# A change to a kernel

A Trainium2 kernel in raw Bass. Each change is traced through the code before it is run; then its result is given, and at the end why.

## The inputs

From the reference program:

~~~python
kernel_name = 'mk_xattn_seq_d1_seqx_r2_aae670'
_drawn_inputs = setup_inputs
def setup_inputs(seed: int=0):
    np.random.seed(seed)
    _w = jnp.asarray
    def _rec_inputs():
        import jax
        import jax.numpy as jnp
        _rk = jax.random.key(seed)
        x = -0.000125 + 0.9999 * jax.random.normal(jax.random.fold_in(_rk, 1), (8, 100, 1024), jnp.float32)
        _lenS = 100 - jax.random.randint(jax.random.fold_in(_rk, 7), (8,), 0, max(1, 100 // 4) + 1, jnp.int32)
        _lenS2 = 722 - jax.random.randint(jax.random.fold_in(_rk, 8), (8,), 0, max(1, 722 // 4) + 1, jnp.int32)
        _ctx_1024P = jax.random.normal(jax.random.fold_in(_rk, 11), (8, 16, 512), jnp.float32)
        _ctx_1024c = jax.random.dirichlet(jax.random.fold_in(_rk, 511), 0.3 * jnp.ones((16,), jnp.float32), (8, 722))
        _ctx_1024t = jnp.einsum('bsk,bkd->bsd', _ctx_1024c, _ctx_1024P)
        _ctx_1024t = _ctx_1024t * jax.lax.rsqrt(jnp.mean(jnp.square(_ctx_1024t)) + 1e-12) * 0.953939
        ctx_1024 = 4.13588e-05 + 0.999923 * (_ctx_1024t + 0.3 * jax.random.normal(jax.random.fold_in(_rk, 611), (8, 722, 512), jnp.float32))
        return (x, ctx_1024)
    x, ctx_1024 = _rec_inputs()
    def _L0_xattn_setup():
        import jax, jax.numpy as jnp
        import numpy as np
        EPS = 1e-06
        def _rmsnorm(x, w):
            var = jnp.mean(jnp.square(x), axis=-1, keepdims=True)
            return x * jax.lax.rsqrt(var + EPS) * w
        key = jax.random.key(seed)
        ks = jax.random.split(key, 6)
        B, N, M = (4, 2048, 1024)
        d_model, memory_dim = (1024, 512)
        hidden_states = jax.random.normal(ks[0], (B, N, d_model), dtype=jnp.float32)
        memory = jax.random.normal(ks[1], (B, M, memory_dim), dtype=jnp.float32)
        W_mem = jax.random.normal(ks[2], (d_model, memory_dim), dtype=jnp.float32) / np.sqrt(memory_dim)
        W_gate = jax.random.normal(ks[3], (d_model, 2 * d_model), dtype=jnp.float32) / np.sqrt(2 * d_model)
        b_gate = jax.random.normal(ks[4], (d_model,), dtype=jnp.float32) * 0.01
        norm_w = jnp.ones((d_model,), dtype=jnp.float32)
        return {'hidden_states': hidden_states, 'memory': memory, 'W_mem': W_mem, 'W_gate': W_gate, 'b_gate': b_gate, 'norm_w': norm_w}
    _L0_xattn_all = _L0_xattn_setup()
    _L0_xattn_in = {k: v for k, v in _L0_xattn_all.items() if k in ('W_mem', 'W_gate', 'b_gate', 'norm_w')}
    del _L0_xattn_all
    return {'x': x, 'ctx_1024': ctx_1024, 'L0_xattn_W_mem': _L0_xattn_in['W_mem'], 'L0_xattn_W_gate': _L0_xattn_in['W_gate'], 'L0_xattn_b_gate': _L0_xattn_in['b_gate'], 'L0_xattn_norm_w': _L0_xattn_in['norm_w']}
def setup_inputs(seed=0):
    import zlib
    import numpy as np
    out = dict(_drawn_inputs(seed))
    spreads = {'L0_xattn_norm_w': (1.0, 0.2)}
    factors = {'L0_xattn_b_gate': 50.344}
    for name, (base, spread) in spreads.items():
        noise = np.random.default_rng([zlib.crc32(name.encode()), seed]).standard_normal(out[name].shape)
        drawn = base * np.exp(spread * noise) if base else spread * noise
        out[name] = jnp.asarray(drawn.astype(out[name].dtype))
    for name, factor in factors.items():
        out[name] = (out[name] * factor).astype(out[name].dtype)
    return out
~~~

## The kernel

This version passes the check below. Parts that the changes do not touch are left out, as marked.

~~~python
from contextlib import ExitStack
import concourse.bass as bass
from concourse import mybir
B, N, D = 8, 100, 1024
M, C = 722, 512
P = 128
R = B * N
H = R // 2
KD, KC = D // P, C // P
MT = M // P
ML = M - MT * P
MH = M // 2
BANK = 512
WB = KD * P
EPS = 1e-6
WARM_UP = 34
FIRST, CHUNK = 416, 128
ROWS2, LATE = (R - FIRST) // CHUNK, R - CHUNK
FC = FIRST // 4
TURN = ((0, 1), (2, 3), (5, 4))
J_MEM = 0
J_GX = J_MEM + KD // 2
J_MC = J_GX + KD
J_G2 = J_MC + KD // 2
STEPS = [(0, 0, FIRST), (1, 0, FIRST), (0, FIRST, R)] + [(t, 0, FIRST) for t in range(2, KD)] \
    + [(t, FIRST, R) for t in range(1, KD - 1)] + [(KD - 1, FIRST, LATE), (KD - 1, LATE, R)]
LAST = len(STEPS) - 1
END0 = STEPS.index((KD - 1, 0, FIRST))
W_HOME = (2, 6, 0, 3, 4, 5, 1, 2)
SPLIT_AT = {n: n + 2 for n in range(KD - 2)}
def build(nc, xT, ctxT, ctxN, w_mem, w_gate_x, w_mem_t, w_gate_mc, b_gate, norm_w, outT, out_rows):
    F32, F32R = mybir.dt.float32, mybir.dt.float32r
    ALU, ACT, AX = mybir.AluOpType, mybir.ActivationFunctionType, mybir.AxisListType
    top = ExitStack()
    with top:
        def sb(scope, name, shape, dt=F32):
            return scope.enter_context(nc.sbuf_tensor(name, shape, dt))
        def sem(name):
            return top.enter_context(nc.semaphore(name))
# ... lines 40 to 43 left out
        acc = sb(top, "acc", [P, KD, R])
# ... lines 45 to 47 left out
        ident = sb(top, "ident", [P, P])
        bias_t = sb(top, "bias_t", [P, KD])
        norm_t = sb(top, "norm_t", [P, KD])
# ... lines 51 to 64 left out
            pt_hi = sb(attn, "pt_hi", [P, MT + 1, N], F32R)
            pt_lo = sb(attn, "pt_lo", [P, MT + 1, N], F32R)
            pc = sb(attn, "pc", [N, C])
        mc = sb(top, "mc", [P, KD, R])
        x_again = sb(top, "x_again", [P, KD, R])
        gate = sb(top, "gate", [P, 2, BANK])
        square = sb(top, "square", [P, 2, BANK])
        square_sum = sb(top, "square_sum", [P, R])
        mean_w = sb(top, "mean_w", [P, 1])
        ones = sb(top, "ones", [P, P])
        minus_half = sb(top, "minus_half", [P, 4])
        rms = sb(top, "rms", [FC, 4])
        rms_late = sb(top, "rms_late", [CHUNK, ROWS2])
        rms_diag = sb(top, "rms_diag", [FC, 4, FC])
        w_hi.append(sb(top, "w_hi2", [P, WB], F32R))
        w_lo.append(sb(top, "w_lo2", [P, WB], F32R))
        q_flat = [a.rearrange("p k r -> p (k r)") for a in (q_hi, q_lo)]
        for i in range(3):
            w_hi.append(q_flat[0][:, i * WB:(i + 1) * WB])
            w_lo.append(q_flat[1][:, i * WB:(i + 1) * WB])
        w_hi.append(sb(top, "w_hi3", [P, WB], F32R))
        w_lo.append(sb(top, "w_lo3", [P, WB], F32R))
        row_out = x_again.rearrange("p k r -> p (k r)")[0:CHUNK, 0:ROWS2 * D]
        ps = top.enter_context(nc.psum_tensor("ps", [P, 8 * BANK], F32))
        def bank(i, cols, rows=P, at=0):
            return ps[0:rows, i * BANK + at:i * BANK + at + cols]
        scores = ps[0:N, 0:2 * (BANK + 1)].rearrange("p (h m) -> p h m", h=2)[:, :, 0:MH]
        GXB, PTB, PTB5, PCB = 2, 4, 5, 6
        G2B, RIB = 4, 3
        def late_mean(i, n=1):
            return bank(6, n, CHUNK, 8 + i) if i < ROWS2 - 1 else bank(7, n, CHUNK, BANK - 1)
        def gate_bank(n):
            r0, r1 = STEPS[n][1:]
            return bank(G2B + n % 2, r1 - r0)
        x_in = [sem(f"x_in{k}") for k in range(KD)]
        x_second_in, second_hi_done, second_lo_done = sem("x_second_in"), sem("second_hi_done"), sem("second_lo_done")
        x_first_in, w_first_in = sem("x_first_in"), [sem(f"w_first_in{i}") for i in range(2)]
        w_in = [sem(f"w_in{s}") for s in range(2)]
        ct_in = [sem(f"ct_in{s}") for s in range(2)]
        cn_in = [sem(f"cn_in{s}") for s in range(2)]
        const_in = sem("const_in")
        xa_in = sem("xa_in")
        stored = sem("stored")
# ... lines 108 to 123 left out
        gate_made = sem("gate_made")
# ... lines 125 to 132 left out
        mc_saved = sem("mc_saved")
        gate_summed, seeded = sem("gate_summed"), sem("seeded")
        gate_done = sem("gate_done")
        gated, fused = sem("gated"), sem("fused")
        squared, weighted = sem("squared"), sem("weighted")
        summed = sem("summed")
        mean_copied = sem("mean_copied")
        rooted, late_rooted = sem("rooted"), sem("late_rooted")
        diag_done = sem("diag_done")
        inv_made = sem("inv_made")
        mean_w_set = sem("mean_w_set")
        late_mean_made = sem("late_mean_made")
        late_squared = sem("late_squared")
        turned = sem("turned")
        out_done = sem("out_done")
        row_left, row_right = sem("row_left"), sem("row_right")
        ct_rows = ctxT.rearrange("b c m -> (b c) m")
        cn_rows = ctxN.rearrange("b m c -> (b m) c")
        wgx_rows = w_gate_x.rearrange("t p n -> (t p) n")
        out_v = outT.rearrange("(k p) r -> p k r", p=P)
        block = top.enter_context(nc.Block())
        @block.sync
        def _(sp):
            def load_x(k):
                sp.dma_start(acc[:, k, :], xT[k * P:(k + 1) * P, :]).then_inc(x_in[k], 16)
            def load_w(j, src, slot):
                if not isinstance(j, int) or j >= 2:
                    sp.wait_ge(w_lo_done, j - 1)
                sp.dma_start(w_stage[:, slot, :], src).then_inc(w_in[slot], 16)
            def load_ctxT(b, first=False):
                for s in range(2):
                    if not first:
                        sp.wait_ge(ct_lo_done, 2 * b - 1 + s)
                    sp.dma_start(ct_stage[:, 2 * s:2 * s + 2, :],
                                 ct_rows[bass.ds(b * C + s * 2 * P, 2 * P), :]
                                 .rearrange("(k p) m -> p k m", p=P)).then_inc(ct_in[s], 16)
            def load_ctx(b, first=False):
                if not first:
                    sp.wait_ge(cn_lo_done, 2 * b - 1)
                sp.dma_start(cn_stage[:, 0:3, :], cn_rows[bass.ds(b * M, 3 * P), :]
                             .rearrange("(t p) c -> p t c", p=P)).then_inc(cn_in[0], 16)
                if not first:
                    sp.wait_ge(cn_lo_done, 2 * b)
                sp.dma_start(cn_stage[:, 3:MT, :], cn_rows[bass.ds(b * M + 3 * P, (MT - 3) * P), :]
                             .rearrange("(t p) c -> p t c", p=P)).then_inc(cn_in[1], 16)
                sp.dma_start(cn_stage[0:ML, MT, :],
                             cn_rows[bass.ds(b * M + MT * P, ML), :]).then_inc(cn_in[1], 16)
            sp.dma_start(acc[:, 0, 0:H], xT[0:P, 0:H]).then_inc(x_first_in, 16)
            for i in range(2):
                cols = slice(i * C // 2, (i + 1) * C // 2)
                sp.dma_start(w_stage[:, 0, cols], w_mem[0][:, cols]).then_inc(w_first_in[i], 16)
            sp.dma_start(acc[:, 0, H:R], xT[0:P, H:R]).then_inc(x_in[0], 16)
            sp.dma_start(w_stage[:, 0, C:WB], w_mem[0][:, C:WB]).then_inc(w_in[0], 16)
            sp.dma_start(acc[:, 1, 0:H], xT[P:2 * P, 0:H]).then_inc(x_second_in, 16)
            sp.dma_start(acc[:, 1, H:R], xT[P:2 * P, H:R]).then_inc(x_in[1], 16)
            load_x(2)
            load_w(1, w_mem[1], 1)
# ... lines 190 to 197 left out
            load_ctx(0, first=True)
            sp.dma_start(bias_t[:, :], b_gate).then_inc(const_in, 16)
            sp.dma_start(norm_t[:, :], norm_w).then_inc(const_in, 16)
            load_w(J_GX, w_gate_x[0], 0)
            load_w(J_GX + 1, w_gate_x[1], 1)
            def ahead(b, slot):
                load_w(J_GX + 2 + b, wgx_rows[bass.ds((b + 2) * P, P), :], slot)
                load_ctxT(b + 1)
                load_ctx(b + 1)
# ... lines 207 to 210 left out
            load_ctx(B - 1)
            load_w(J_MC + 1, w_mem_t[1], 1)
            load_w(J_MC + 2, w_mem_t[2], 0)
            load_w(J_MC + 3, w_mem_t[3], 1)
            load_w(J_G2, w_gate_mc[0], 0)
            sp.wait_ge(mc_made, 1)
            sp.dma_start(x_again[:, :, :], xT.rearrange("(k p) r -> p k r", p=P)).then_inc(xa_in, 16)
            for t in range(1, KD):
                load_w(J_G2 + t, w_gate_mc[t], t % 2)
            for k in range(0, KD, 2):
                sp.wait_ge(out_done, k + 2)
                sp.dma_start(out_v[:, k:k + 2, :], acc[:, k:k + 2, 0:FIRST]).then_inc(stored, 16)
            for i in range(ROWS2):
                sp.wait_ge(row_left, i + 1)
                sp.wait_ge(row_right, i + 1)
                sp.dma_start(out_rows[i * CHUNK:(i + 1) * CHUNK, :],
                             row_out[:, i * D:(i + 1) * D]).then_inc(stored, 16)
            sp.wait_ge(stored, 16 * (KD // 2 + ROWS2))
        @block.tensor
        def _(pe):
            def three(outs, weight, stream, first, last, onto=False):
                (wh, wl), done = weight, None
                for wgt, part in ((wh, 0), (wh, 1), (wl, 0)):
                    for h, o in enumerate(outs):
                        done = nc.tensor.matmul(o, wgt, stream[h][part],
                                                start=first and wgt is wh and part == 0,
                                                stop=last and wgt is wl, skip_group_check=onto)
                return done
            def w_tile(slot, i):
                return w_hi[slot][:, i * P:(i + 1) * P], w_lo[slot][:, i * P:(i + 1) * P]
            def halves(hi, lo, k):
                return [(hi[:, k, h * H:(h + 1) * H], lo[:, k, h * H:(h + 1) * H]) for h in range(2)]
# ... lines 243 to 295 left out
            def gate_x(slot, k0, k1):
                for k in range(k0, k1):
                    last = three([bank(GXB, H), bank(GXB + 1, H)], w_tile(slot, k),
                                 halves(act_hi, act_lo, k), k == 0, k == KD - 1)
                return last
            def step(b, slot, cuts):
                def fill(i):
                    if cuts[i] < cuts[i + 1]:
                        last = gate_x(slot, cuts[i], cuts[i + 1])
                        if cuts[i + 1] == KD:
                            last.then_inc(w_used, 1)
# ... lines 307 to 350 left out
            def mc_block(q, slot, free, first_tile=0):
                pe.wait_ge(w_lo_done, J_MC + 1 + q)
                for u in range(first_tile, 2):
                    if free:
                        pe.wait_ge(mc_saved, 2 * q + u - 1)
                    for k in range(KC):
                        done = three([bank(2 * u, H), bank(2 * u + 1, H)], w_tile(slot, u * KC + k),
                                     halves(q_hi, q_lo, k), k == 0, k == KC - 1)
                    done.then_inc(mc_made, 1)
            pe.wait_ge(w_lo_done, J_MC + 1)
            for h in range(2):
                pe.wait_ge(at_lo_done, B // 2 if h == 0 else B)
                for k in range(KC):
                    done = three([bank(h, H)], w_tile(0, k), [halves(q_hi, q_lo, k)[h]], k == 0, k == KC - 1)
# ... lines 365 to 369 left out
            mc_block(3, 1, True)
            def gate_mc(n, after=None, work=None):
                t, r0, r1 = STEPS[n]
                pe.wait_ge(w_lo_done, J_G2 + 1 + t)
                if n >= 2:
                    pe.wait_ge(seeded, n - 1)
                for k in range(KD):
                    if n == 0:
                        pe.wait_ge(mc_lo_done, k + 1)
                    done = three([gate_bank(n)], w_tile(W_HOME[t], k), [(act_hi[:, k, r0:r1], act_lo[:, k, r0:r1])],
                                 k == 0 and n < 2, k == KD - 1, onto=n >= 2)
                    if k == after:
                        work()
                done.then_inc(gate_made, 1)
            def mean_first():
                pe.wait_ge(summed, END0 + 1)
                for i in range(4):
                    done = nc.tensor.matmul(bank(6, 1, FC, i), square_sum[:, i * FC:(i + 1) * FC], mean_w[:, :],
                                            start=True, stop=True)
                done.then_inc(mean_made, 1)
            def inverse():
                pe.wait_ge(diag_done, 4)
                for i in range(4):
                    done = nc.tensor.matmul(bank(RIB, FC, P, i * FC), ones[0:FC, :], rms_diag[:, i, :],
                                            start=True, stop=True)
                done.then_inc(inv_made, 1)
            def late_sums(i):
                at = FIRST + i * CHUNK
                return square_sum[:, at:at + CHUNK]
            def turn(i, t0, t1):
                at = FIRST + i * CHUNK
                for t in range(t0, t1):
                    done = nc.tensor.transpose(bank(TURN[i][t // 4], P, CHUNK, t % 4 * P), acc[:, t, at:at + CHUNK],
                                               ident[:, :])
                return done
            for n in range(END0 + 2):
                gate_mc(n)
            gate_mc(END0 + 2, 4, mean_first)
            gate_mc(END0 + 3, 4, inverse)
            for n in range(END0 + 4, LAST + 1):
                gate_mc(n)
            pe.wait_ge(summed, LAST)
            for i in range(ROWS2 - 1):
                done = nc.tensor.matmul(late_mean(i), late_sums(i), mean_w[:, :], start=True, stop=True)
            done.then_inc(late_mean_made, 1)
            pe.wait_ge(weighted, LAST)
            turn(0, 0, KD).then_inc(turned, 1)
            pe.wait_ge(late_squared, 1)
            nc.tensor.matmul(late_mean(ROWS2 - 1), late_sums(ROWS2 - 1), mean_w[:, :], start=True, stop=False)
            nc.tensor.matmul(late_mean(ROWS2 - 1), square[:, LAST % 2, 0:CHUNK], mean_w[:, :],
                             start=False, stop=True).then_inc(late_mean_made, 1)
            pe.wait_ge(out_done, KD)
            turn(1, 0, KD).then_inc(turned, 1)
            pe.wait_ge(weighted, LAST + 1)
            turn(2, 0, KD).then_inc(turned, 1)
        @block.scalar
        def _(act):
            def split_w(j, slot, free=None, home=None):
                act.wait_ge(w_in[slot], 8 * (j - slot) + 16)
                if free is not None:
                    act.wait_ge(*free)
                elif not isinstance(j, int) or j >= 2:
                    act.wait_ge(w_used, j - 1)
                home = slot if home is None else home
                nc.scalar.activation(w_hi[home][:, :], w_stage[:, slot, :], ACT.Copy).then_inc(w_hi_done, 1)
            def split_x(k):
                act.wait_ge(x_in[k], 16)
                nc.scalar.activation(act_hi[:, k, :], acc[:, k, :], ACT.Copy).then_inc(x_hi_done, 1)
            def split_ctxT(b):
                if not isinstance(b, int) or b > 0:
                    act.wait_ge(scores_made, 2 * b)
                for s in range(2):
                    act.wait_ge(ct_in[s], 16 * b + 16)
                    nc.scalar.activation(ct_hi[:, 2 * s:2 * s + 2, :], ct_stage[:, 2 * s:2 * s + 2, :],
                                         ACT.Copy).then_inc(ct_hi_done, 1)
            def split_ctx(b, part):
                if part == 0:
                    if not isinstance(b, int) or b > 0:
                        act.wait_ge(pc_made, b)
                    act.wait_ge(cn_in[0], 16 * b + 16)
                    nc.scalar.activation(cn_hi[:, 0:3, :], cn_stage[:, 0:3, :], ACT.Copy).then_inc(cn_hi_done, 1)
                else:
                    act.wait_ge(cn_in[1], 32 * b + 32)
                    nc.scalar.activation(cn_hi[:, 3:MT, :], cn_stage[:, 3:MT, :], ACT.Copy)
                    nc.scalar.activation(cn_hi[0:ML, MT, :], cn_stage[0:ML, MT, :],
                                         ACT.Copy).then_inc(cn_hi_done, 1)
            act.wait_ge(x_first_in, 16)
            nc.scalar.activation(act_hi[:, 0, 0:H], acc[:, 0, 0:H], ACT.Copy).then_inc(first_hi_done, 1)
            for i in range(2):
                cols = slice(i * C // 2, (i + 1) * C // 2)
                act.wait_ge(w_first_in[i], 16)
                nc.scalar.activation(w_hi[0][:, cols], w_stage[:, 0, cols], ACT.Copy).then_inc(first_hi_done, 1)
            act.wait_ge(x_in[0], 16)
            nc.scalar.activation(act_hi[:, 0, H:R], acc[:, 0, H:R], ACT.Copy).then_inc(x_hi_done, 1)
            act.wait_ge(w_in[0], 16)
            nc.scalar.activation(w_hi[0][:, C:WB], w_stage[:, 0, C:WB], ACT.Copy).then_inc(w_hi_done, 1)
            act.wait_ge(x_second_in, 16)
            nc.scalar.activation(act_hi[:, 1, 0:H], acc[:, 1, 0:H], ACT.Copy).then_inc(second_hi_done, 1)
            act.wait_ge(x_in[1], 16)
            nc.scalar.activation(act_hi[:, 1, H:R], acc[:, 1, H:R], ACT.Copy).then_inc(x_hi_done, 1)
            split_x(2)
            split_w(1, 1)
# ... lines 472 to 482 left out
            for h in range(2):
                for c in range(KC):
# ... lines 485 to 488 left out
                    nc.scalar.activation(q_hi[:, c, h * H:(h + 1) * H], bank(c + 4 * h, H),
                                         ACT.Copy).then_inc(q_hi_done, 1)
            def save_gate(b):
                nc.scalar.activation(acc[:, bass.ds(b, 1), 0:H].rearrange("p k r -> p (k r)"), bank(GXB, H),
                                     ACT.Copy).then_inc(gx_saved, 1)
            def step(b, slot, more):
# ... lines 495 to 502 left out
                nc.scalar.activation(pt_hi[:, 0:MT, :], bank(PTB, MT * N).rearrange("p (t n) -> p t n", n=N),
                                     ACT.Copy)
                nc.scalar.activation(pt_hi[0:ML, MT, :], bank(PTB5, N, ML, KC * N), ACT.Copy).then_inc(pt_hi_done, 1)
                if more:
                    split_ctxT(b + 1)
                act.wait_ge(pc_made, b + 1)
                act.wait_ge(inv_set, b + 1)
                nc.scalar.activation(pc[:, :], bank(PCB, C, N), ACT.Copy,
                                     scale=row_inv[:, :]).then_inc(pc_scaled, 1)
                act.wait_ge(pcT_made, b + 1)
                if more:
                    save_gate(b)
                nc.scalar.activation(q_hi[:, :, bass.ds(b * N, N)],
                                     bank(PTB5, KC * N).rearrange("p (c n) -> p c n", n=N),
                                     ACT.Copy).then_inc(at_hi_done, 1)
                if not more:
                    act.wait_ge(w_used, J_GX + 1 + b)
# ... lines 520 to 527 left out
            def mc_tile(k, u):
                act.wait_ge(mc_made, k + 1)
                src = ps[:, 2 * u * BANK:(2 * u + 2) * BANK].rearrange("p (h m) -> p h m", h=2)[:, :, 0:H]
                nc.scalar.activation(act_hi[:, bass.ds(k, 1), :].rearrange("p k (h r) -> p (k h) r", h=2), src,
                                     ACT.Copy)
                nc.scalar.activation(mc[:, bass.ds(k, 1), :].rearrange("p k (h r) -> p (k h) r", h=2), src,
                                     ACT.Copy).then_inc(mc_saved, 1)
            def split_gate_w(t):
                if t < 2:
                    free = (mc_made, 1)
                elif t < 7:
                    free = (mc_made, 6 if t == 2 else KD)
                else:
                    free = (gate_made, 3)
                split_w(J_G2 + t, t % 2, free, W_HOME[t])
# ... lines 543 to 549 left out
            def sigmoid(n):
                t, r0, r1 = STEPS[n]
                part = gate[:, n % 2, 0:r1 - r0]
                if n < 2:
                    act.wait_ge(gate_summed, n + 1)
                else:
                    act.wait_ge(fused, n - 1)
                    act.wait_ge(gate_made, n + 1)
                nc.scalar.activation(part, part if n < 2 else gate_bank(n), ACT.Sigmoid,
                                     bias=bias_t[:, t:t + 1]).then_inc(gate_done, 1)
            def seed(n):
                t, r0, r1 = STEPS[n]
                act.wait_ge(gate_done, n - 1)
                nc.scalar.activation(gate_bank(n), acc[:, t, r0:r1], ACT.Copy).then_inc(seeded, 1)
            def weigh(n):
                t, r0, r1 = STEPS[n]
                nc.scalar.activation(acc[:, t, r0:r1], acc[:, t, r0:r1], ACT.Copy,
                                     scale=norm_t[:, t:t + 1]).then_inc(weighted, 1)
            def finish(n):
                t, r0, r1 = STEPS[n]
                act.wait_ge(fused, n + 1)
                if n >= 2:
                    act.wait_ge(summed, n - 1)
                nc.scalar.activation(square[:, n % 2, 0:r1 - r0], acc[:, t, r0:r1], ACT.Square).then_inc(squared, 1)
                act.wait_ge(squared, n + 1)
                weigh(n)
            act.wait_ge(gx_saved, 2 * B)
            for n in range(LAST + 1):
                if n in SPLIT_AT:
                    split_gate_w(SPLIT_AT[n])
                early = n == END0 + 1 or n >= LAST - 1
                if early:
                    finish(n - 1)
                sigmoid(n)
                if n + 2 <= LAST:
                    seed(n + 2)
                if n > 0 and not early:
                    finish(n - 1)
            act.wait_ge(late_squared, 1)
            weigh(LAST)
            for i in range(ROWS2):
                act.wait_ge(late_rooted, 1 + (i == ROWS2 - 1))
                act.wait_ge(turned, i + 1)
                nc.scalar.activation(row_out[:, i * D:i * D + BANK], bank(TURN[i][0], BANK, CHUNK), ACT.Copy,
                                     scale=rms_late[:, i:i + 1]).then_inc(row_left, 1)
        @block.vector
        def _(dve):
            def minus(out, whole, hi):
                return nc.vector.tensor_tensor(out, whole, hi.bitcast(F32), ALU.subtract)
            def split_w(j, slot, home=None):
                dve.wait_ge(w_hi_done, j + 1)
                home = slot if home is None else home
                minus(w_lo[home][:, :], w_stage[:, slot, :], w_hi[home][:, :]).then_inc(w_lo_done, 1)
            def split_x(k):
                dve.wait_ge(x_hi_done, k + 1)
                minus(act_lo[:, k, :], acc[:, k, :], act_hi[:, k, :]).then_inc(x_lo_done, 1)
            def split_ctxT(b):
                for s in range(2):
                    dve.wait_ge(ct_hi_done, 2 * b + s + 1)
                    minus(ct_lo[:, 2 * s:2 * s + 2, :], ct_stage[:, 2 * s:2 * s + 2, :],
                          ct_hi[:, 2 * s:2 * s + 2, :]).then_inc(ct_lo_done, 1)
            def split_ctx(b, part):
                dve.wait_ge(cn_hi_done, 2 * b + part + 1)
                if part == 0:
                    minus(cn_lo[:, 0:3, :], cn_stage[:, 0:3, :], cn_hi[:, 0:3, :]).then_inc(cn_lo_done, 1)
                else:
                    minus(cn_lo[:, 3:MT, :], cn_stage[:, 3:MT, :], cn_hi[:, 3:MT, :])
                    minus(cn_lo[0:ML, MT, :], cn_stage[0:ML, MT, :], cn_hi[0:ML, MT, :]).then_inc(cn_lo_done, 1)
            nc.vector.memset(idle_work[:, :], 0.0).then_inc(idle_work_set, 1)
            dve.wait_ge(first_hi_done, 1)
            minus(act_lo[:, 0, 0:H], acc[:, 0, 0:H], act_hi[:, 0, 0:H]).then_inc(first_lo_done, 1)
            for i in range(2):
                cols = slice(i * C // 2, (i + 1) * C // 2)
                dve.wait_ge(first_hi_done, i + 2)
                minus(w_lo[0][:, cols], w_stage[:, 0, cols], w_hi[0][:, cols]).then_inc(first_lo_done, 1)
            dve.wait_ge(x_hi_done, 1)
            minus(act_lo[:, 0, H:R], acc[:, 0, H:R], act_hi[:, 0, H:R]).then_inc(x_lo_done, 1)
            dve.wait_ge(w_hi_done, 1)
            minus(w_lo[0][:, C:WB], w_stage[:, 0, C:WB], w_hi[0][:, C:WB]).then_inc(w_lo_done, 1)
            dve.wait_ge(second_hi_done, 1)
            minus(act_lo[:, 1, 0:H], acc[:, 1, 0:H], act_hi[:, 1, 0:H]).then_inc(second_lo_done, 1)
            dve.wait_ge(x_hi_done, 2)
            minus(act_lo[:, 1, H:R], acc[:, 1, H:R], act_hi[:, 1, H:R]).then_inc(x_lo_done, 1)
            split_x(2)
            split_w(1, 1)
# ... lines 635 to 650 left out
            def save_gate(b):
                dve.wait_ge(w_used, J_GX + 1 + b)
                nc.vector.tensor_copy(acc[:, bass.ds(b, 1), H:R].rearrange("p k r -> p (k r)"),
                                      bank(GXB + 1, H)).then_inc(gx_saved, 1)
            def step(b, slot, more):
                for h in range(2):
                    dve.wait_ge(scores_made, 2 * b + h + 1)
                    nc.vector.reduce_max(top_score[:, h:h + 1], bank(h, MH + 1, N), AX.X).then_inc(top_found, 1)
                dve.wait_ge(top_found, 2 * b + 2)
                nc.vector.tensor_scalar(neg_top[:, :], top_score[:, 0:1], top_score[:, 1:2],
# ... lines 661 to 688 left out
            def mc_tile(k, u):
                dve.wait_ge(mc_saved, k + 1)
                minus(*(a[:, bass.ds(k, 1), :].rearrange("p k r -> p (k r)") for a in (act_lo, mc, act_hi)))\
                    .then_inc(mc_lo_done, 1)
            def split_gate_w(t):
                split_w(J_G2 + t, t % 2, W_HOME[t])
# ... lines 695 to 703 left out
            def sum_squares(n):
                rows = square_sum[:, slice(*STEPS[n][1:])]
                dve.wait_ge(squared, n + 1)
                if n > 0:
                    dve.wait_ge(summed, n)
                nc.vector.tensor_tensor(rows, rows, square[:, n % 2, 0:rows.shape[1]], ALU.add).then_inc(summed, 1)
            def gate_sum(n):
                t, r0, r1 = STEPS[n]
                dve.wait_ge(gate_made, n + 1)
                nc.vector.tensor_tensor(gate[:, n % 2, 0:r1 - r0], gate_bank(n), acc[:, t, r0:r1],
                                        ALU.add).then_inc(gate_summed, 1)
            def gate_times(n):
                t, r0, r1 = STEPS[n]
                part = gate[:, n % 2, 0:r1 - r0]
                dve.wait_ge(gate_done, n + 1)
                nc.vector.tensor_tensor(part, part, mc[:, t, r0:r1], ALU.mult).then_inc(gated, 1)
            def fuse(n):
                t, r0, r1 = STEPS[n]
                dve.wait_ge(gated, n + 1)
                nc.vector.tensor_tensor(acc[:, t, r0:r1], gate[:, n % 2, 0:r1 - r0], x_again[:, t, r0:r1],
                                        ALU.add).then_inc(fused, 1)
            def diagonals():
                dve.wait_ge(rooted, 1)
                for i in range(4):
                    nc.vector.tensor_scalar(rms_diag[:, i, :], ident[0:FC, 0:FC], rms[:, i:i + 1], None,
                                            ALU.mult).then_inc(diag_done, 1)
            def output(k):
                rows = acc[:, k, 0:FIRST]
                nc.vector.tensor_tensor(rows, rows, bank(RIB, FIRST), ALU.mult).then_inc(out_done, 1)
            for n in range(END0 + 1):
                if n < 2:
# ... lines 735 to 744 left out
            dve.wait_ge(mean_made, 1)
            nc.vector.tensor_scalar(rms[:, :], bank(6, 4, FC), EPS, None, ALU.add).then_inc(mean_copied, 1)
            diagonals()
            done = 0
            for n in range(END0 + 2, LAST):
                gate_times(n)
                fuse(n)
                sum_squares(n - 1)
                if n == END0 + 3:
                    dve.wait_ge(weighted, END0 + 1)
                    dve.wait_ge(inv_made, 1)
                while done < min(KD, 2 * (n - END0 - 2)):
                    output(done)
                    done += 1
            sum_squares(LAST - 1)
            def late_mean_plus_eps(late, at, n):
                dve.wait_ge(late_mean_made, late + 1)
                nc.vector.tensor_scalar(rms_late[:, at:at + n], late_mean(at, n), EPS, None,
                                        ALU.add).then_inc(mean_copied, 1)
            gate_times(LAST)
            late_mean_plus_eps(0, 0, ROWS2 - 1)
            fuse(LAST)
            part = acc[:, KD - 1, LATE:R]
            dve.wait_ge(fused, LAST + 1)
            nc.vector.tensor_tensor(square[:, LAST % 2, 0:CHUNK], part, part, ALU.mult).then_inc(late_squared, 1)
            def right_half(i):
                dve.wait_ge(late_rooted, 1 + (i == ROWS2 - 1))
                dve.wait_ge(turned, i + 1)
                nc.vector.tensor_scalar(row_out[:, i * D + BANK:(i + 1) * D], bank(TURN[i][1], BANK, CHUNK),
                                        rms_late[:, i:i + 1], None, ALU.mult).then_inc(row_right, 1)
            late_mean_plus_eps(1, ROWS2 - 1, 1)
            for i in range(ROWS2):
                right_half(i)
        @block.gpsimd
        def _(pool):
            nc.gpsimd.memset(ident[:, :], 0.0).then_inc(ident_zeroed, 1)
            pool.wait_ge(ident_zeroed, 1)
            nc.gpsimd.affine_select(out=ident[:, :], in_=ident[:, :], compare_op=ALU.not_equal, fill=1.0,
                                    base=0, pattern=[[-1, P]], channel_multiplier=1).then_inc(consts_set, 1)
            pool.wait_ge(mean_w_set, 4)
            pool.wait_ge(mean_copied, 1)
            nc.gpsimd.tensor_tensor(rms[:, :], rms[:, :], minus_half[0:FC, :], ALU.pow).then_inc(rooted, 1)
            for late, at, n in ((0, 0, ROWS2 - 1), (1, ROWS2 - 1, 1)):
                pool.wait_ge(mean_copied, late + 2)
                part = rms_late[:, at:at + n]
                nc.gpsimd.tensor_tensor(part, part, minus_half[0:CHUNK, 0:n], ALU.pow).then_inc(late_rooted, 1)
def kernel(x, ctx_1024, L0_xattn_W_mem, L0_xattn_W_gate, L0_xattn_b_gate, L0_xattn_norm_w):
    import numpy as np
    import concourse.bacc as bacc
    from concourse.bass_utils import run_bass_kernel_spmd
    x, ctx, wm, wg = (np.asarray(a) for a in (x, ctx_1024, L0_xattn_W_mem, L0_xattn_W_gate))
    wg = wg.reshape(KD, P, 2, KD, P).transpose(2, 0, 4, 3, 1)
    arrays = {
        "xT": x.reshape(R, D).T,
        "ctxT": ctx.transpose(0, 2, 1),
        "ctxN": ctx,
        "w_mem": wm.reshape(KD // 2, 2, P, C).transpose(0, 2, 1, 3).reshape(KD // 2, P, WB),
        "w_gate_x": wg[0].reshape(KD, P, WB),
        "w_mem_t": wm.reshape(KD // 2, 2, P, KC, P).transpose(0, 4, 1, 3, 2).reshape(KD // 2, P, WB),
        "w_gate_mc": wg[1].reshape(KD, P, WB),
        "b_gate": np.asarray(L0_xattn_b_gate).reshape(KD, P).T,
        "norm_w": np.asarray(L0_xattn_norm_w).reshape(KD, P).T,
    }
    arrays = {k: np.ascontiguousarray(v) for k, v in arrays.items()}
    nc = bacc.Bacc("TRN2", target_bir_lowering=False, num_devices=1)
    args = [nc.dram_tensor(k, v.shape, mybir.dt.from_np(v.dtype), kind="ExternalInput").ap()
            for k, v in arrays.items()]
    out = nc.dram_tensor("outT", (D, FIRST), mybir.dt.float32, kind="ExternalOutput").ap()
    out_rows = nc.dram_tensor("out_rows", (R - FIRST, D), mybir.dt.float32, kind="ExternalOutput").ap()
    build(nc, *args, out, out_rows)
    got = run_bass_kernel_spmd(nc, [arrays], core_ids=[0]).results[0]
    return np.concatenate([got["outT"].T, got["out_rows"]]).reshape(B, N, D)
~~~

## The check

Each version is built for the chip and then run in the instruction-level simulator with its race detector on. The run must end, and the outputs must be finite and agree with the reference within bounds. A version can fail by a data race, a semaphore race, a deadlock, NaN or inf, wrong values, a read of memory that it has not written, or a refusal by the build. The simulator fills memory that was never written with NaN and refuses most reads of bytes that still belong to an earlier tile.

## Change 1, to the kernel above

~~~diff
--- before.py
+++ after.py
@@ -14,16 +14,18 @@
 WB = KD * P
 EPS = 1e-6
 WARM_UP = 34
-FIRST, CHUNK = 416, 128
-ROWS2, LATE = (R - FIRST) // CHUNK, R - CHUNK
+FIRST, SMALL = 512, 32
+CHUNKS = ((FIRST, FIRST + P), (FIRST + P, FIRST + 2 * P), (R - SMALL, R))
+PAIRS = P // SMALL
+NC = len(CHUNKS)
 FC = FIRST // 4
-TURN = ((0, 1), (2, 3), (5, 4))
+TURN, MEANS = ((0, 1), (2, 3), (5, 6)), (6, 7, 4)
 J_MEM = 0
 J_GX = J_MEM + KD // 2
 J_MC = J_GX + KD
 J_G2 = J_MC + KD // 2
 STEPS = [(0, 0, FIRST), (1, 0, FIRST), (0, FIRST, R)] + [(t, 0, FIRST) for t in range(2, KD)] \
-    + [(t, FIRST, R) for t in range(1, KD - 1)] + [(KD - 1, FIRST, LATE), (KD - 1, LATE, R)]
+    + [(t, FIRST, R) for t in range(1, KD)]
 LAST = len(STEPS) - 1
 END0 = STEPS.index((KD - 1, 0, FIRST))
 W_HOME = (2, 6, 0, 3, 4, 5, 1, 2)
@@ -74,7 +76,9 @@
         ones = sb(top, "ones", [P, P])
         minus_half = sb(top, "minus_half", [P, 4])
         rms = sb(top, "rms", [FC, 4])
-        rms_late = sb(top, "rms_late", [CHUNK, ROWS2])
+        rms_late = sb(top, "rms_late", [P, NC])
+        small = sb(top, "small", [P, 2, P])
+        small_sum = sb(top, "small_sum", [P, 2, P])
         rms_diag = sb(top, "rms_diag", [FC, 4, FC])
         w_hi.append(sb(top, "w_hi2", [P, WB], F32R))
         w_lo.append(sb(top, "w_lo2", [P, WB], F32R))
@@ -84,15 +88,17 @@
             w_lo.append(q_flat[1][:, i * WB:(i + 1) * WB])
         w_hi.append(sb(top, "w_hi3", [P, WB], F32R))
         w_lo.append(sb(top, "w_lo3", [P, WB], F32R))
-        row_out = x_again.rearrange("p k r -> p (k r)")[0:CHUNK, 0:ROWS2 * D]
+        row_out = x_again.rearrange("p k r -> p (k r)")[:, 0:2 * D + D // PAIRS]
         ps = top.enter_context(nc.psum_tensor("ps", [P, 8 * BANK], F32))
         def bank(i, cols, rows=P, at=0):
             return ps[0:rows, i * BANK + at:i * BANK + at + cols]
         scores = ps[0:N, 0:2 * (BANK + 1)].rearrange("p (h m) -> p h m", h=2)[:, :, 0:MH]
         GXB, PTB, PTB5, PCB = 2, 4, 5, 6
         G2B, RIB = 4, 3
-        def late_mean(i, n=1):
-            return bank(6, n, CHUNK, 8 + i) if i < ROWS2 - 1 else bank(7, n, CHUNK, BANK - 1)
+        def late_mean(i):
+            return bank(MEANS[i], 1, P, 8)
+        def small_part(t):
+            return small[:, t % 2, t // 2 * SMALL:(t // 2 + 1) * SMALL]
         def gate_bank(n):
             r0, r1 = STEPS[n][1:]
             return bank(G2B + n % 2, r1 - r0)
@@ -142,7 +148,6 @@
         inv_made = sem("inv_made")
         mean_w_set = sem("mean_w_set")
         late_mean_made = sem("late_mean_made")
-        late_squared = sem("late_squared")
         turned = sem("turned")
         out_done = sem("out_done")
         row_left, row_right = sem("row_left"), sem("row_right")
@@ -220,12 +225,16 @@
             for k in range(0, KD, 2):
                 sp.wait_ge(out_done, k + 2)
                 sp.dma_start(out_v[:, k:k + 2, :], acc[:, k:k + 2, 0:FIRST]).then_inc(stored, 16)
-            for i in range(ROWS2):
+            for i in range(NC):
                 sp.wait_ge(row_left, i + 1)
                 sp.wait_ge(row_right, i + 1)
-                sp.dma_start(out_rows[i * CHUNK:(i + 1) * CHUNK, :],
-                             row_out[:, i * D:(i + 1) * D]).then_inc(stored, 16)
-            sp.wait_ge(stored, 16 * (KD // 2 + ROWS2))
+                if i < NC - 1:
+                    sp.dma_start(out_rows[i * P:(i + 1) * P, :],
+                                 row_out[:, i * D:(i + 1) * D]).then_inc(stored, 16)
+                else:
+                    sp.dma_start(out_rows[i * P:i * P + SMALL, :].rearrange("r (u c) -> u r c", u=PAIRS),
+                                 row_out[:, i * D:i * D + D // PAIRS]).then_inc(stored, 16)
+            sp.wait_ge(stored, 16 * (KD // 2 + NC))
         @block.tensor
         def _(pe):
             def three(outs, weight, stream, first, last, onto=False):
@@ -393,14 +402,20 @@
                     done = nc.tensor.matmul(bank(RIB, FC, P, i * FC), ones[0:FC, :], rms_diag[:, i, :],
                                             start=True, stop=True)
                 done.then_inc(inv_made, 1)
-            def late_sums(i):
-                at = FIRST + i * CHUNK
-                return square_sum[:, at:at + CHUNK]
+            def chunk_mean(i):
+                a, b = CHUNKS[i]
+                sums, last = (square_sum[:, a:b], square[:, LAST % 2, a - FIRST:b - FIRST]) if i < NC - 1                     else (small_sum[:, 0, :], small_sum[:, 1, :])
+                pe.wait_ge(squared, LAST + 1 + i)
+                nc.tensor.matmul(late_mean(i), sums, mean_w[:, :], start=True, stop=False)
+                nc.tensor.matmul(late_mean(i), last, mean_w[:, :], start=False, stop=True).then_inc(late_mean_made, 1)
             def turn(i, t0, t1):
-                at = FIRST + i * CHUNK
+                a, b = CHUNKS[i]
                 for t in range(t0, t1):
-                    done = nc.tensor.transpose(bank(TURN[i][t // 4], P, CHUNK, t % 4 * P), acc[:, t, at:at + CHUNK],
-                                               ident[:, :])
+                    done = nc.tensor.transpose(bank(TURN[i][t // 4], P, P, t % 4 * P), acc[:, t, a:b], ident[:, :])
+                return done
+            def turn_small():
+                for j in range(2):
+                    done = nc.tensor.transpose(bank(TURN[NC - 1][j], P), small[:, j, :], ident[:, :])
                 return done
             for n in range(END0 + 2):
                 gate_mc(n)
@@ -408,20 +423,19 @@
             gate_mc(END0 + 3, 4, inverse)
             for n in range(END0 + 4, LAST + 1):
                 gate_mc(n)
-            pe.wait_ge(summed, LAST)
-            for i in range(ROWS2 - 1):
-                done = nc.tensor.matmul(late_mean(i), late_sums(i), mean_w[:, :], start=True, stop=True)
-            done.then_inc(late_mean_made, 1)
             pe.wait_ge(weighted, LAST)
-            turn(0, 0, KD).then_inc(turned, 1)
-            pe.wait_ge(late_squared, 1)
-            nc.tensor.matmul(late_mean(ROWS2 - 1), late_sums(ROWS2 - 1), mean_w[:, :], start=True, stop=False)
-            nc.tensor.matmul(late_mean(ROWS2 - 1), square[:, LAST % 2, 0:CHUNK], mean_w[:, :],
-                             start=False, stop=True).then_inc(late_mean_made, 1)
+            turn(0, 0, KD - 1)
             pe.wait_ge(out_done, KD)
-            turn(1, 0, KD).then_inc(turned, 1)
-            pe.wait_ge(weighted, LAST + 1)
-            turn(2, 0, KD).then_inc(turned, 1)
+            turn(1, 0, KD - 1)
+            pe.wait_ge(summed, LAST + 1)
+            for i in range(NC - 1):
+                chunk_mean(i)
+                pe.wait_ge(weighted, LAST + 1 + i)
+                turn(i, KD - 1, KD).then_inc(turned, 1)
+            chunk_mean(NC - 1)
+            pe.wait_ge(weighted, LAST + NC)
+            pe.wait_ge(mean_copied, 2)
+            turn_small().then_inc(turned, 1)
         @block.scalar
         def _(act):
             def split_w(j, slot, free=None, home=None):
@@ -563,6 +577,9 @@
                 nc.scalar.activation(gate_bank(n), acc[:, t, r0:r1], ACT.Copy).then_inc(seeded, 1)
             def weigh(n):
                 t, r0, r1 = STEPS[n]
+                if r1 == R:
+                    nc.scalar.activation(small_part(t), acc[:, t, R - SMALL:R], ACT.Copy, scale=norm_t[:, t:t + 1])
+                    r1 = R - SMALL
                 nc.scalar.activation(acc[:, t, r0:r1], acc[:, t, r0:r1], ACT.Copy,
                                      scale=norm_t[:, t:t + 1]).then_inc(weighted, 1)
             def finish(n):
@@ -574,10 +591,10 @@
                 act.wait_ge(squared, n + 1)
                 weigh(n)
             act.wait_ge(gx_saved, 2 * B)
-            for n in range(LAST + 1):
+            for n in range(LAST):
                 if n in SPLIT_AT:
                     split_gate_w(SPLIT_AT[n])
-                early = n == END0 + 1 or n >= LAST - 1
+                early = n == END0 + 1
                 if early:
                     finish(n - 1)
                 sigmoid(n)
@@ -585,12 +602,32 @@
                     seed(n + 2)
                 if n > 0 and not early:
                     finish(n - 1)
-            act.wait_ge(late_squared, 1)
-            weigh(LAST)
-            for i in range(ROWS2):
-                act.wait_ge(late_rooted, 1 + (i == ROWS2 - 1))
+            finish(LAST - 1)
+            act.wait_ge(gate_made, LAST + 1)
+            act.wait_ge(fused, LAST - 1)
+            for a, b in CHUNKS:
+                at = slice(a - FIRST, b - FIRST)
+                nc.scalar.activation(gate[:, LAST % 2, at], gate_bank(LAST)[:, at], ACT.Sigmoid,
+                                     bias=bias_t[:, KD - 1:KD]).then_inc(gate_done, 1)
+            act.wait_ge(summed, LAST - 1)
+            for i, (a, b) in enumerate(CHUNKS):
+                part = acc[:, KD - 1, a:b]
+                act.wait_ge(fused, LAST + 1 + i)
+                if i < NC - 1:
+                    nc.scalar.activation(square[:, LAST % 2, a - FIRST:b - FIRST], part,
+                                         ACT.Square).then_inc(squared, 1)
+                else:
+                    nc.scalar.activation(small_sum[:, 1, :].rearrange("p (u r) -> p u r", u=PAIRS),
+                                         part.unsqueeze(1).to_broadcast([P, PAIRS, SMALL]),
+                                         ACT.Square).then_inc(squared, 1)
+                act.wait_ge(squared, LAST + 1 + i)
+                nc.scalar.activation(part if i < NC - 1 else small_part(KD - 1), part, ACT.Copy,
+                                     scale=norm_t[:, KD - 1:KD]).then_inc(weighted, 1)
+            for i in range(NC):
+                act.wait_ge(late_rooted, i + 1)
                 act.wait_ge(turned, i + 1)
-                nc.scalar.activation(row_out[:, i * D:i * D + BANK], bank(TURN[i][0], BANK, CHUNK), ACT.Copy,
+                turned_left = bank(TURN[i][0], BANK if i < NC - 1 else P)
+                nc.scalar.activation(row_out[:, i * D:i * D + turned_left.shape[1]], turned_left, ACT.Copy,
                                      scale=rms_late[:, i:i + 1]).then_inc(row_left, 1)
         @block.vector
         def _(dve):
@@ -757,24 +794,32 @@
                     output(done)
                     done += 1
             sum_squares(LAST - 1)
-            def late_mean_plus_eps(late, at, n):
-                dve.wait_ge(late_mean_made, late + 1)
-                nc.vector.tensor_scalar(rms_late[:, at:at + n], late_mean(at, n), EPS, None,
-                                        ALU.add).then_inc(mean_copied, 1)
-            gate_times(LAST)
-            late_mean_plus_eps(0, 0, ROWS2 - 1)
-            fuse(LAST)
-            part = acc[:, KD - 1, LATE:R]
-            dve.wait_ge(fused, LAST + 1)
-            nc.vector.tensor_tensor(square[:, LAST % 2, 0:CHUNK], part, part, ALU.mult).then_inc(late_squared, 1)
+            dve.wait_ge(summed, LAST)
+            nc.vector.tensor_copy(small_sum[:, 0, :].rearrange("p (u r) -> p u r", u=PAIRS),
+                                  square_sum[:, R - SMALL:R].unsqueeze(1).to_broadcast([P, PAIRS, SMALL]))                .then_inc(summed, 1)
+            for i, (a, b) in enumerate(CHUNKS):
+                part = gate[:, LAST % 2, a - FIRST:b - FIRST]
+                dve.wait_ge(gate_done, LAST + 1 + i)
+                nc.vector.tensor_tensor(part, part, mc[:, KD - 1, a:b], ALU.mult).then_inc(gated, 1)
+                dve.wait_ge(gated, LAST + 1 + i)
+                nc.vector.tensor_tensor(acc[:, KD - 1, a:b], part, x_again[:, KD - 1, a:b],
+                                        ALU.add).then_inc(fused, 1)
+            def late_mean_plus_eps(i):
+                dve.wait_ge(late_mean_made, i + 1)
+                nc.vector.tensor_scalar(rms_late[:, i:i + 1], late_mean(i), EPS, None, ALU.add).then_inc(mean_copied, 1)
             def right_half(i):
-                dve.wait_ge(late_rooted, 1 + (i == ROWS2 - 1))
+                dve.wait_ge(late_rooted, i + 1)
                 dve.wait_ge(turned, i + 1)
-                nc.vector.tensor_scalar(row_out[:, i * D + BANK:(i + 1) * D], bank(TURN[i][1], BANK, CHUNK),
+                turned_right = bank(TURN[i][1], BANK if i < NC - 1 else P)
+                cols = turned_right.shape[1]
+                nc.vector.tensor_scalar(row_out[:, i * D + cols:i * D + 2 * cols], turned_right,
                                         rms_late[:, i:i + 1], None, ALU.mult).then_inc(row_right, 1)
-            late_mean_plus_eps(1, ROWS2 - 1, 1)
-            for i in range(ROWS2):
-                right_half(i)
+            late_mean_plus_eps(0)
+            late_mean_plus_eps(1)
+            right_half(0)
+            late_mean_plus_eps(2)
+            right_half(1)
+            right_half(2)
         @block.gpsimd
         def _(pool):
             nc.gpsimd.memset(ident[:, :], 0.0).then_inc(ident_zeroed, 1)
@@ -784,10 +829,10 @@
             pool.wait_ge(mean_w_set, 4)
             pool.wait_ge(mean_copied, 1)
             nc.gpsimd.tensor_tensor(rms[:, :], rms[:, :], minus_half[0:FC, :], ALU.pow).then_inc(rooted, 1)
-            for late, at, n in ((0, 0, ROWS2 - 1), (1, ROWS2 - 1, 1)):
-                pool.wait_ge(mean_copied, late + 2)
-                part = rms_late[:, at:at + n]
-                nc.gpsimd.tensor_tensor(part, part, minus_half[0:CHUNK, 0:n], ALU.pow).then_inc(late_rooted, 1)
+            for i in range(NC):
+                pool.wait_ge(mean_copied, i + 2)
+                part = rms_late[:, i:i + 1]
+                nc.gpsimd.tensor_tensor(part, part, minus_half[:, 0:1], ALU.pow).then_inc(late_rooted, 1)
 def kernel(x, ctx_1024, L0_xattn_W_mem, L0_xattn_W_gate, L0_xattn_b_gate, L0_xattn_norm_w):
     import numpy as np
     import concourse.bacc as bacc
~~~

### Trace

1. The hunks, in order.
 - Constants: FIRST 416→512, FC 104→128, CHUNKS (512,640),(640,768),(768,800), NC=3, PAIRS=4, new TURN and MEANS; the columns FIRST:R of the last tile are no longer two steps.
 - SBUF: rms_late [P,3], new small and small_sum [P,2,128], row_out flat 0:2304 of x_again.
 - PSUM: late_mean in banks 6, 7, 4 at column 8; small_part added; semaphore late_squared removed.
 - SP: three row stores, the last through a rearranged DRAM view.
 - PE: chunk_mean, turn, turn_small and a new tail.
 - ACT: weigh also fills small; the loop stops at LAST-1; chunked sigmoid, square, weigh; output copies.
 - DVE: replicated sums, chunked gate and fuse, a mean per chunk, right halves.
 - Pool: three pow instructions.

2. Indices. STEPS: 0,1 are (0..1, 0, 512); 2 is (0,512,800); 3..8 are t=2..7 over 0:512; 9..15 are t=1..7 over 512:800. So END0=8 and LAST=15. A step is 512 or 288 columns wide: one bank, and it fits gate and square [P,2,512]. mean_first reads four 128-column slices, exactly 0:512; inverse fills bank 3 with 4*128 columns. FC=128 is legal for ident, ones and partitions.

3. Does the PSUM seeding still hold with wider steps? Steps 0 and 1 use start=True over columns 0:512 of banks 4 and 5, setting those bits. Later groups use start False onto ACT seeds, with at most 512 columns. The Trainium skill's PSUM page says that a matmul without the first flag adds where the bit is set and that ACT writes leave bits alone. No start=True touches bank 4 or 5 until chunk_mean(2), after step 15. Every seeded column has its bit set.

4. Loop counts. seed runs for 2..15 (ACT n=0..13), 14 increments; gate_mc(15) waits seeded 14. DVE runs n=10..14. Outputs: n=11 does 2, n=12 4, n=13 6, n=14 min(8,8)=8. So out_done reaches 8 despite one trip fewer. At n=11 it waits weighted 9 and inv_made 1; PE makes inverse inside gate_mc(11), whose seed comes at ACT n=9. ACT n=14 does sigmoid(14), finish(13), then finish(14), which waits fused 15 and summed 13; DVE supplies fused 15 before sum_squares(13). No cycle there.

5. Tail counts. After the loops gate_done, fused, gated, squared and weighted stand at 15. Chunk i raises each to 16+i, and waits are LAST+1+i = 16+i. summed is 15 after sum_squares(14), and 16 after the replicated copy; PE waits 16. ACT waits summed 14 before overwriting square slot 1, last read by sum_squares(13). It waits fused 14 before overwriting gate slot 1, last read by fuse(13). All have one producing engine.

6. Is there a deadlock in the tail? PE needs weighted 15, out_done 8, summed 16, squared 16: none needs PE output past gate_mc(15). ACT does all three squares and weighs before its first turned wait. DVE does all three fuses before its first late_mean_made wait. DVE eps(1) needs late_mean_made 2, and PE gets there after squared 17. turn_small needs mean_copied 2, given by eps(0). Pool i waits mean_copied i+2: 2, 3, 4. right_half(0) before eps(2) needs only late_rooted 1 and turned 1. The chain runs out.

7. PSUM sharing.
 - Banks 0,1: turn 0, read after turned 1.
 - Banks 2,3: turn 1; output reads of bank 3 are closed by `pe.wait_ge(out_done, KD)`.
 - Bank 4: late mean 2 after squared 18, long after sigmoid(14) read it.
 - Bank 5: turn_small after weighted 18, hence after ACT's sigmoids of step 15.
 - Bank 6: late mean 0 at column 8 would be overwritten by turn_small j=1. The line `pe.wait_ge(mean_copied, 2)` holds it until DVE has read; the first mean made that count 1, late mean 0 makes it 2.
 - Bank 7: late mean 1 only, in the printed tail.
 ACT and DVE row copies of one chunk use different banks.

8. Does weigh lose anything for rows 768:800? With r1==R (t=0..6) it writes small_part(t) from acc, then weighs acc[512:768]. The increment sits on the second activation; ScalarE's queue is strict FIFO as the Trainium skill's PSUM page states, but completion of the first is a further matter. The second ACTIVATE's increment comes after it in the same in-order stream, and before PE reads small there are three further weigh increments with waits on squared (`act.wait_ge(squared, LAST + 1 + i)`) in that stream. For t=6, squared 16, 17, 18 are increments of later ACT instructions. The order holds. small_part(7) carries its own increment, 18.

9. Are small and small_sum completely written? t=0..7 map to plane t%2, columns 32*(t//2): 0,32,64,96 in each plane, all 128. small_sum plane 0 comes from DVE, plane 1 from ACT; both broadcast 32 columns into [P,4,32]. Squares are of unweighted fused values, since chunk 2's acc is never weighted. Column u*32+r gives row r's mean on partition u*32+r, the layout of the transposed small.

10. Small output: partition u*32+r, plane j, column c is feature (2u+j)*128+c = 256u+128j+c. row_out columns 2048:2176 hold j=0 and 2176:2304 j=1. The DRAM view iterates u, r, c with c=256: the same order. Can the DMA take shape [4,32,256] against [128,256]? Both have 32768 elements, and the SBUF side steps partitions in dim 0 only, which is legal. The printed code has no equally mismatched pair and the Trainium skill does not say whether the builder compares shapes; this remains a risk, not a finding.

11. row_out covers flat 0:2304 of x_again, k=0..2. The fuses still pending then read k=7 (flat 5600 on). Row copies follow turned 1, hence fused 16; every read of k=0..2 is past. New pow operands are [128,1] SBUF on Pool. minus_half's memset is partly left out, though mean_w_set 4 is still awaited.

12. Space in bytes per partition, taking the named late tensors: acc, mc, x_again 76800; act_hi/lo 51200; q_hi/lo 25600; gate and square 8192; square_sum 3200; w parts 0,1,2,3 32768; w_stage 8192; ident and ones 1024; rms_diag 2048; small pair 2048; tiny ones about 112. Sum 211184, against about 208 KiB. Growth is 2432. About 1.8 KB remains, less idle_work if it lives for the whole kernel; its line is left out, so the total cannot be finished.

13. Weighing. No printed count, bank or byte leads to a race, stall or wrong value. The riskiest new access is turn_small's write to bank 6, closed by `pe.wait_ge(mean_copied, 2)`. The remaining doubts are build refusals: unequal DMA shapes and a tight SBUF. The forecast is a pass, with a build refusal as the alternative.

Verdict before the run: it passes the check (chance of passing: 70 in 100).

### Result

The version passed the check. It also gave the right result on a Trainium2 chip.

## Why change 1 passed

A near version failed with a data race:

~~~text
PsumBankConflict: PSUM bank conflict (core 0): PE WRITE(ps) and the earlier DVE READ(ps) both use PSUM bank 6, partitions 0-31, and nothing orders them: the earlier instruction is DVE instruction #229 and engine PE is only synchronized with DVE instructions through #226.
Prior Instruction I-2931 : DVE TensorScalarPtr wait:S[late_mean_made]>=1 out=[dt.float32@rms_late_set:[[3, 128], [1, 1]]] in=[dt.float32@ps_set+3080:[[4096, 128], [1, 1]], 0.000001] op0=AluOpType.add reverse0=False op1=AluOpType.bypass reverse1=False apply_transpose=False is_tensor_scalar_addr=False is_scalar_tensor_tensor=False is_tensor_tensor_scan=False negate_second_output=False  update:S[mean_copied]++1
[cut]
~~~

From that version to this one:

~~~diff
--- before.py
+++ after.py
@@ -20,5 +20,5 @@
 NC = len(CHUNKS)
 FC = FIRST // 4
-TURN, TURN_SMALL = ((0, 1), (2, 3)), 7
+TURN, MEANS = ((0, 1), (2, 3), (5, 6)), (6, 7, 4)
 J_MEM = 0
 J_GX = J_MEM + KD // 2
@@ -97,5 +97,5 @@
         G2B, RIB = 4, 3
         def late_mean(i):
-            return bank(6, 1, P, 8 + i)
+            return bank(MEANS[i], 1, P, 8)
         def small_part(t):
             return small[:, t % 2, t // 2 * SMALL:(t // 2 + 1) * SMALL]
@@ -416,5 +416,5 @@
             def turn_small():
                 for j in range(2):
-                    done = nc.tensor.transpose(bank(TURN_SMALL, P, P, j * P), small[:, j, :], ident[:, :])
+                    done = nc.tensor.transpose(bank(TURN[NC - 1][j], P), small[:, j, :], ident[:, :])
                 return done
             for n in range(END0 + 2):
@@ -435,4 +435,5 @@
             chunk_mean(NC - 1)
             pe.wait_ge(weighted, LAST + NC)
+            pe.wait_ge(mean_copied, 2)
             turn_small().then_inc(turned, 1)
         @block.scalar
@@ -626,5 +627,5 @@
                 act.wait_ge(late_rooted, i + 1)
                 act.wait_ge(turned, i + 1)
-                turned_left = bank(TURN[i][0], BANK) if i < NC - 1 else bank(TURN_SMALL, P)
+                turned_left = bank(TURN[i][0], BANK if i < NC - 1 else P)
                 nc.scalar.activation(row_out[:, i * D:i * D + turned_left.shape[1]], turned_left, ACT.Copy,
                                      scale=rms_late[:, i:i + 1]).then_inc(row_left, 1)
@@ -810,5 +811,5 @@
                 dve.wait_ge(late_rooted, i + 1)
                 dve.wait_ge(turned, i + 1)
-                turned_right = bank(TURN[i][1], BANK) if i < NC - 1 else bank(TURN_SMALL, P, P, P)
+                turned_right = bank(TURN[i][1], BANK if i < NC - 1 else P)
                 cols = turned_right.shape[1]
                 nc.vector.tensor_scalar(row_out[:, i * D + cols:i * D + 2 * cols], turned_right,
~~~

The easiest place to break is PE writing a bank while DVE still reads a late mean from it. `late_mean_plus_eps(0)` reads `late_mean(0)` on DVE. PE meanwhile goes on to `chunk_mean(1)`, whose waits are on `squared` and, before it, `weighted`, with no wait for DVE's read.

In the near version `late_mean` was `bank(6, 1, P, 8 + i)`, so all three means shared bank 6. Its message names the DVE read: `ps` offset 3080 = 6*512 + 8, waiting `late_mean_made` >= 1 and raising `mean_copied`, which is mean 0. The PE write is not identified; likely it is a matmul of `chunk_mean(1)`. Different columns do not help: the PSUM page and the message both count bank and 32-partition quadrant.

In this version `MEANS` is `(6, 7, 4)`, so each mean has its own bank and the next `chunk_mean` cannot meet the previous read. Bank 6 gets one later writer, since `TURN[2]` is `(5, 6)` and `turn_small` writes it with j=1. `pe.wait_ge(mean_copied, 2)` covers that: `mean_first`'s read makes the count 1, DVE's read of mean 0 makes it 2. Bank 4 is free for mean 2, since `squared` 18 follows the sigmoid of step 14 on ACT, and bank 7 has no other printed use in the tail. A version with the banks split but without that wait was not run.

The trace in hindsight. The forecast was right. Step 7 decided it: it gave each mean's bank its users and closed bank 6 with `pe.wait_ge(mean_copied, 2)`. It did not say why the means sit in three banks, namely that `chunk_mean(1)` may run beside DVE's read of mean 0, which is the likely failing pair in the near version. Recounted and correct: END0 8, LAST 15, `out_done` 8, counts 16 to 18 in the tail, 211184 bytes. The result settles step 10's doubt about the [4,32,256] view against [128,256], and step 12's doubt about space. Steps 11 and 12 leaned partly on left-out lines, for `minus_half` and `idle_work`.

To carry over. When small PSUM results made in sequence by PE are read by DVE, check for each PE write whether the previous reader of that whole bank, not just of those columns, has been waited for, or whether the banks differ.
